# A change to a kernel

A Trainium2 kernel in raw Bass. Each change is traced through the code before it is run; then its result is given, and at the end why.

## The inputs

The reference program's inputs, by name, type and shape:

~~~text
L0_attn_a_x: float32 [16, 512, 128]
L0_attn_a_Wqk: float32 [128, 256]
L0_attn_a_bqk: float32 [256]
L0_attn_a_Wv: float32 [128, 128]
L0_attn_a_bv: float32 [128]
L0_attn_a_Wn: float32 [128, 16]
L0_attn_a_bn: float32 [16]
L0_attn_a_Wo: float32 [128, 128]
L0_attn_a_bo: float32 [128]
L0_attn_b_wq: float32 [128, 128]
L0_attn_b_bq: float32 [128]
L0_attn_b_wk: float32 [128, 128]
L0_attn_b_bk: float32 [128]
L0_attn_b_wv: float32 [128, 128]
L0_attn_b_bv: float32 [128]
L0_attn_b_wo: float32 [128, 128]
L0_attn_b_bo: float32 [128]
L0_ffn_router_w: float32 [128, 16]
L0_ffn_gate_w: float32 [16, 128, 128]
L0_ffn_up_w: float32 [16, 128, 128]
L0_ffn_down_w: float32 [16, 128, 128]
~~~

## The kernel

This version passes the check below. Parts that the changes do not touch are left out, as marked.

~~~python
from contextlib import ExitStack
import concourse.bass as bass
from concourse import mybir
F32 = mybir.dt.float32
BF16 = mybir.dt.bfloat16
I32 = mybir.dt.int32
U32 = mybir.dt.uint32
ALU = mybir.AluOpType
ACT = mybir.ActivationFunctionType
AX = mybir.AxisListType
P = 128
D = 128
H = 16
DH = D // H
GH = 4
NG = H // GH
E = 16
K = 2
B = 16
SEQ = 512
TB = SEQ // P
T = B * SEQ
NT = T // P
CAP = -(-T * K * 5 // (E * 4))
UT = 2
UR = UT * P
SPAN = K * CAP + UR
GU = 2
GT = GU * UT
NX = 4
HALFB = B // 2
FIRST = (0, HALFB, 0, HALFB)
LAST = (HALFB, B, HALFB, B)
END = (HALFB, B, B + HALFB, 2 * B)
UNITS = -(-(HALFB * SEQ * K // UR + E - 1) // (GU * NX)) * GU * NX
GRP = UNITS // GU
DUMMY = E * SPAN
UNSENT = DUMMY + UR
ZROW = UNITS * UR
MID = B // 2
TOPU = 6
QG = P // NG
# ... lines 43 to 49 left out
SCALE = float(DH) ** -0.5
CALLS = B + 3
LNMAX = -(-K * CAP // UR)
def build(nc, w, out):
    ctx = ExitStack()
    with ctx:
        def sb(name, shape, dt=F32):
            return ctx.enter_context(nc.sbuf_tensor(name, shape, dt))
# ... lines 58 to 64 left out
        ybufA = nc.dram_tensor("ybufA", [ZROW + P, D], F32).ap()
        ybufB = nc.dram_tensor("ybufB", [ZROW + P, D], F32).ap()
# ... lines 67 to 70 left out
        slots = sb("slots", [P, NT * K], I32)
# ... lines 72 to 85 left out
        cols = sb("cols", [P, 7])
# ... lines 87 to 93 left out
        before = sb("before", [P, P], BF16)
# ... lines 95 to 131 left out
        oneh = sb("oneh", [P, TB, K, E], BF16)
        ohnew = sb("ohnew", [P, K * E])
        ohsum = sb("ohsum", [P, K * E], BF16)
        rkoh = sb("rkoh", [P, TB * K, E])
        rank = sb("rank", [P, TB, K])
        keep = sb("keep", [P, TB, K])
        sbase = sb("sbase", [P, TB, K])
        soff = sb("soff", [P, TB, K])
        sval = sb("sval", [P, TB, K])
# ... lines 141 to 147 stand in the diff
        cnt = sb("cnt", [P, K, E])
        ntok = sb("ntok", [P, E])
        over = sb("over", [P, E, LNMAX])
        ntile = sb("ntile", [P, E])
        tend = sb("tend", [P, E])
        tstart = sb("tstart", [P, E])
        rowofs = [sb(f"rowof{h}", [P, E]) for h in range(2)]
        past = sb("past", [P, E])
        reached = sb("reached", [P, E])
# ... lines 157 to 165 left out
        shift = sb("shift", [P, NT * K])
# ... lines 167 to 171 left out
        tableA = sb("tableA", [1, 2 * UNITS], I32)
        tableB = sb("tableB", [1, 2 * UNITS], I32)
        table = (tableA, tableB)
        tails = sb("tails", [1, E], I32)
# ... lines 176 to 208 left out
        ainv = sb("ainv", [P, 1])
        cxm = sb("cxm", [P, P])
        cwo = sb("cwo", [P, D])
        pair = [ctx.enter_context(nc.psum_tensor(f"pair{i}", [P, 2, 512], F32)) for i in range(RING)]
        bank = [pb(f"bank{i}") for i in range(2)] + [pair[i // 2][:, i % 2, :] for i in range(2 * RING)]
        names = ("w_in w_in2 vm_zero consts1 consts2 consts3 headof_done qbias_done ms0 ms1 wnr x_in0 x_in1 bias_added " + " ".join(f"{k}_{n}" for k in ("att", "ffn") for n in "xn_ready tp_done xT_ready".split()) + " stats moments rs rs_pool rstd_ready "
                 ""
                 "x1_ready logits_done lmax_done lsub_done lexp_done lsum_done linv_done top_done topi_done topf_done oneh_done "
# ... lines 217 to 223 stand in the diff
                 "cw_done ainv_done cw_ready bo_done x_out settled xnf_free fetched")
        s = {n: sem(n) for n in names.split()}
        def rs_before(call):
            return 11 * min(call, CALLS + 2) + 2 * max(call - CALLS - 2, 0)
        block = ctx.enter_context(nc.Block())
        def tiles_of(b):
            return bass.ds(b * TB, TB)
        x_b = w["x"].rearrange("b (t p) d -> b p t d", p=P)
# ... lines 232 to 236 left out
        def each_batch(eng, body):
# ... lines 238 to 242 left out
            body(B - 2, B // 2 - 1, 0, fetch=False)
            body(B - 1, B // 2 - 1, 1, next=False, fetch=False)
        def each_batch_b(eng, body):
            body(0, 0, 0, last=False, before=False)
            body(1, 0, 1, before=False)
# ... lines 248 to 250 left out
            body(B - 2, B // 2 - 1, 0, fetch=False)
            body(B - 1, B // 2 - 1, 1, next=False, fetch=False)
        def each_four(eng, body):
            body(0, 0, 0, 0, last=False, before=False)
            body(1, 0, 1, 1, before=False)
# ... lines 256 to 258 left out
            body(B - 2, B // 2 - 1, 0, 2, fetch=False)
            body(B - 1, B // 2 - 1, 1, 3, next=False, fetch=False)
        def clear_tails(eng, seg, experts):
            eng.wait_ge(s["tables"], 2 * seg + 1)
            for e in experts:
                row = eng.value_load(tails[0:1, e:e + 1], min_val=0, max_val=DUMMY - UR)
                eng.dma_start(disp[seg % 2][bass.ds(row, UR), :].rearrange("(p a) d -> p (a d)", a=UT),
                              zeros[:, :]).then_inc(s["zeroed"], 16)
        def second(g):
            return g % B >= HALFB
        def nth_second(g):
            return g // B * HALFB + g % B - HALFB
        def weights_of(eng, seg, g, count):
            at = g * GU + UNITS
            return nc.values_load_multi_w_load_instructions(
                table[seg % 2][0:1, at:at + count * GU], engines=[eng], min_val=0, max_val=E - 1)[1]
        @block.sync
        def _(sp):
            for h in range(2):
                sp.sem_inc(s[f"y_out{h}"], AHEAD)
            for dst, src in ((a_wq[:, :], w["a_Wqk"][:, 0:D]), (a_wk[:, :], w["a_Wqk"][:, D:2 * D]),
                             (a_wkv[:, 0:D], w["a_Wqk"][:, D:2 * D]), (a_wkv[:, D:2 * D], w["a_Wv"]),
                             (a_wn[:, :], w["a_Wn"]), (a_wo[:, :], w["a_Wo"]),
                             (cols[:, 0:1], w["a_bqk"][0:D].rearrange("(p a) -> p a", a=1)),
                             (cols[:, 1:2], w["a_bqk"][D:2 * D].rearrange("(p a) -> p a", a=1)),
                             (cols[:, 5:6], w["a_bnr"].rearrange("(p a) -> p a", a=1)),
# ... lines 285 to 296 left out
            for dst, src in ((f_w[:, :, 0:D], w["f_gate"].rearrange("e d h -> d e h")),
# ... lines 298 to 301 left out
                             (cols[:, 3:4], w["b_bq"].rearrange("(p a) -> p a", a=1)),
                             (cols[:, 4:5], w["b_bk"].rearrange("(p a) -> p a", a=1)),
                             (cols[:, 6:7], w["b_bv"].rearrange("(p a) -> p a", a=1)),
# ... lines 305 to 312 left out
            for y in ybuf:
                sp.dma_start(y[ZROW:ZROW + P, :], zeros[:, 0:D]).then_inc(s["zeroed"], 16)
# ... lines 315 to 318 left out
            def load(seg, g):
# ... lines 320 to 324 left out
                for u in range(GU):
                    sp.dma_start(xe[seg % 2][r][:, UT * u:UT * (u + 1), :], disp[seg % 2][bass.ds(rows[u], UR), :].rearrange(
# ... lines 327 to 341 left out
            def experts(seg):
                def store(g):
                    sp.wait_ge(s["y_ready"], g + 2 + seg * GRP)
                    at = g * GU * UR
                    sp.dma_start(ybuf[seg % 2][at:at + GU * UR, :].rearrange("(u p a) d -> p u (a d)", p=P, a=UT),
# ... lines 347 to 362 left out
            for i in range(B):
                sp.wait_ge(s["combined"], i + 1 + B)
# ... lines 365 to 367 left out
        def _(pool):
# ... lines 369 to 375 left out
            pool.memset(before[:, :], 1.0)
# ... lines 377 to 381 left out
            for k in range(K):
                pool.memset(ksign[:, :, k], 2.0 * k - 1.0)
                pool.memset(kbase[:, :, k], float(CAP - 1 + k - UNSENT)).then_inc(s["ms0"], 1)
# ... lines 385 to 389 left out
            pool.affine_select(out=before[:, :], in_=before[:, :], compare_op=ALU.is_ge, fill=0.0, base=-1,
# ... lines 391 to 410 left out
            def send(g, i, h):
                pool.wait_ge(s["slots_ready"], g + 1)
                area = disp[second(g)]
                if g == HALFB:
                    pool.wait_ge(s["zeroed"], 16 * (4 + E))
                for j in range(TB):
                    for k in range(K):
                        pool.indirect_dma_start(
                            out=area, out_offset=bass.IndirectOffsetOnAxis(ap=sli[h][:, K * j + k:K * j + k + 1], axis=0),
                            in_=xnf[h][:, j, :], in_offset=None, bounds_check=DUMMY - 1, oob_is_err=False,
                        ).then_inc(s[f"sent{h}"], 16)
            def places(b, g, h):
                cols = slice(b * TB * K, (b + 1) * TB * K)
                pool.wait_ge(s["rk_done"], g + 2)
# ... lines 425 to 429 left out
                else:
                    pool.tensor_scalar(keep[:, :, :], rank[:, :, :], float(CAP), None, ALU.is_lt)
# ... lines 432 to 434 left out
                pool.tensor_tensor(sgo[:, :, :], sbase[:, :, :], soff[:, :, :], ALU.add).then_inc(s["sgo_done"], 1)
                pool.tensor_tensor(wts[:, cols].rearrange("p (t k) -> p t k", k=K), topw[:, :, :], keep[:, :, :], ALU.mult)
                pool.wait_ge(s["sgo_done"], g + 1)
                pool.tensor_tensor(sval[:, :, :], sgo[:, :, :], keep[:, :, :], ALU.mult).then_inc(s["sval_done"], 1)
                pool.tensor_copy(expt[:, cols].rearrange("p (t k) -> p t k", k=K), topf[:, :, :])
                pool.wait_ge(s["sval_done"], g + 1)
                pool.tensor_scalar(sli[h][:, :].rearrange("p (t k) -> p t k", k=K), sval[:, :, :], float(UNSENT), None,
                                   ALU.add).then_inc(s["slots_ready"], 1)
                pool.tensor_scalar(sent_at[:, cols].rearrange("p (t k) -> p t k", k=K), sval[:, :, :], float(UNSENT), None,
                                   ALU.add).then_inc(s["w_ready"], 1)
            def sent(i, h):
# ... lines 446 to 457 stand in the diff
                xb = xs[:, tiles_of(b), :]
                pool.tensor_tensor(xb, xb, row[:, :].unsqueeze(1).to_broadcast([P, TB, D]), ALU.add).then_inc(s["bias_added"], 1)
            pool.wait_ge(s["w_in"], 16 * 13)
            def copies(seg, g):
                at = seg * GRP + g
                if g == 0:
                    pool.wait_ge(s["tables"], 2 * (seg + 1))
                    pool.wait_ge(s["w_in2"], 16 * 11)
                if at >= NX:
                    pool.wait_ge(s["y_done"], at - NX + 1)
                ex = weights_of(mybir.EngineType.Pool, seg, g, 1)
                for u in range(GU):
                    last = pool.tensor_copy(unit_w[g % NX][:, u, :], f_w[:, bass.ds(ex[u], 1), :].rearrange("p a n -> p (a n)"))
# ... lines 471 to 479 left out
            def attention_a(b, u, h, last=True, next=True, fetch=True, before=True):
# ... lines 481 to 484 left out
                if not next:
# ... lines 486 to 490 left out
                if before:
# ... lines 492 to 507 left out
            fetch(0, 0)
            fetch(1, 1)
# ... lines 510 to 514 left out
            def key_differences(n, k):
                pool.wait_ge(s["bkT_ready"], n + 1)
                pool.tensor_tensor(kTs[k][:, SEQ:], kTs[k][:, 0:HALF], kTs[k][:, HALF:SEQ], ALU.subtract).then_inc(s["kdiff_done"], 1)
            def normed(b, n, dst, kind, q, call):
                pool.wait_ge(s["rstd_ready"], call + 1)
                at = slice(q * TB, q * TB + TB)
                pool.tensor_tensor(dst[:, :, :], xs[:, tiles_of(b), :], mv[:, at, 0:1].to_broadcast([P, TB, D]),
                                   ALU.subtract).then_inc(s[kind + "_scaled"], 1)
                pool.wait_ge(s[kind + "_scaled"], n - B + 1)
                pool.tensor_tensor(dst[:, :, :], dst[:, :, :], rstd[:, at].unsqueeze(2).to_broadcast([P, TB, D]),
                                   ALU.mult).then_inc(s[kind + "_xn_ready"], 1)
            def newton(call, W):
                at = 11 * (call - CALLS - 2)
                pool.wait_ge(s["rs"], rs_before(call) + 2)
                for r in range(3):
                    y, z = lny[r % 2], (lny[1 - r % 2] if r < 2 else rstd)
                    if r:
                        pool.wait_ge(s["rs_pool"], at + 4 * r)
                    pool.tensor_tensor(lnt[:, 0:W], y[:, 0:W], y[:, 0:W], ALU.mult).then_inc(s["rs_pool"], 1)
                    pool.wait_ge(s["rs_pool"], at + 4 * r + 1)
                    pool.tensor_tensor(lnu[:, 0:W], lnt[:, 0:W], lnh[:, 0:W], ALU.mult).then_inc(s["rs_pool"], 1)
                    pool.wait_ge(s["rs_pool"], at + 4 * r + 2)
                    pool.tensor_scalar(lnt[:, 0:W], lnu[:, 0:W], 1.5, None, ALU.add).then_inc(s["rs_pool"], 1)
                    pool.wait_ge(s["rs_pool"], at + 4 * r + 3)
                    last = pool.tensor_tensor(z[:, 0:W], lnt[:, 0:W], y[:, 0:W], ALU.mult)
                    last.then_inc(s["rs_pool" if r < 2 else "rstd_ready"], 1)
            def body(b, u, h, x, last=True, next=True, fetch_=True, before=True):
                if not next:
                    for g in range(NX):
                        copies(2, g)
                if fetch_:
                    if b + 2 == HALFB:
                        stored(1)
# ... lines 548 to 559 stand in the diff
                    normed(b - 1, b - 1 + B, xnf[1 - h], "ffn", 0, b + 2 + CALLS)
                if fetch_:
                    normed(b + 2, b + 2 + B, xnb[(x + 2) % 4], "att", int(last), b + 2 + CALLS)
            normed(0, B, xnb[0], "att", 0, CALLS)
            normed(1, B + 1, xnb[1], "att", 0, CALLS + 1)
            key_differences(0, 0)
            each_four(pool, lambda b, u, h, x, last=True, next=True, fetch=True, before=True: body(b, u, h, x, last, next, fetch, before))
            selected_rows(B - 1)
            places(B - 2, 2 * B - 2, 0)
# ... lines 569 to 575 left out
            fetch(B, 0)
            fetch(B + 1, 1)
            for b in range(2, B):
                if b == HALFB:
                    stored(3)
                fetch(B + b, b % 2)
        @block.scalar
        def _(act):
# ... lines 584 to 586 left out
            act.activation(cols[:, 2:3], cols[:, 5:6], ACT.Copy, scale=-1.0).then_inc(s["wnr"], 1)
# ... lines 588 to 591 left out
            def apply_norm(b, n, dst, kind, q, call):
# ... lines 593 to 595 left out
                for j in range(TB):
                    at = q * TB + j
                    last = act.activation(dst[:, j, :], xs[:, b * TB + j, :], ACT.Identity, bias=nmr[:, at:at + 1],
                                          scale=rstd[:, at:at + 1])
# ... lines 600 to 604 left out
            def log_scale(b):
                act.wait_ge(s["n_done"], b + 1)
                act.activation(einv[:, :], bank[3][:, :], ACT.Exp, bias=cols[:, 2:3], scale=-1.0).then_inc(s["einv_ready"], 1)
            def keys_turns(b, h):
                act.wait_ge(s["k_done"], b + 1)
                act.activation(kTs[h][:, 0:SEQ], bank[3][:, :], ACT.Identity, bias=cols[:, 1:2]).then_inc(s["kT_ready"], 1)
# ... lines 611 to 617 left out
            def attention_a(b, u, h, last=True, next=True, fetch=True, before=True):
                if before:
# ... lines 620 to 622 left out
                if next:
                    turned(b + 1, "att", xnT, bank[3])
                    log_scale(b + 1)
                if next:
# ... lines 627 to 630 left out
                if fetch:
# ... lines 632 to 640 left out
            def experts(seg, pieces=None):
# ... lines 642 to 650 left out
                def copies(g, ex):
                    act.wait_ge(s["y_done"], base + g - NX + 1)
                    for u in range(GU):
                        last = act.activation(unit_w[g % NX][:, u, :], f_w[:, bass.ds(ex[u], 1), :].rearrange("p a n -> p (a n)"),
# ... lines 655 to 674 left out
            def masked_q(n, k, turns=range(GH)):
                if 0 in turns:
                    act.wait_ge(s["bproj_done"], 2 * n + 1)
                for j in turns:
                    last = act.activation(apart[k][:, j, :], bank[0][:, :], ACT.Identity, bias=qbias[:, j:j + 1],
                                          scale=inturn[:, j:j + 1])
                if GH - 1 in turns:
                    last.then_inc(s["qm_ready"], 1)
            def keys(n, k):
                act.wait_ge(s["bproj_done"], 2 * n + 2)
                act.activation(kTs[k][:, 0:SEQ], bank[0][:, :], ACT.Identity, bias=cols[:, 4:5]).then_inc(s["bkT_ready"], 1)
# ... lines 686 to 704 left out
                    act.activation(rel[n % RING][:, q, :], pair[n % RING][:, q, HALF:SEQ], ACT.Relu).then_inc(s["relu_done"], 1)
            def body(b, u, h, x, last=True, next=True, fetch=True, before=True):
                for n in range(PAIRS):
                    first_half_above(b, n)
                    if last and n == 3:
                        largest(b - 1)
                    if before and n == 5:
                        turned(b - 2 + B, "ffn", xfT)
                    if next and n == 7:
# ... lines 714 to 726 stand in the diff
                    if last and n == 21:
                        context_x(b - 1)
            def start_b(g):
                if g == 2:
                    act.wait_ge(s["qbias_done"], 1)
                    act.wait_ge(s["vout_done"], 1)
                    act.activation(voutb[:, :], bank[1][:, 0:D], ACT.Copy).then_inc(s["voutb_done"], 1)
                if g == 12:
                    turned(B, "att", xnT)
                if g == 13:
                    masked_q(0, 0, range(2))
                if g == 14:
                    masked_q(0, 0, range(2, GH))
# ... lines 740 to 764 left out
        def _(dve):
            dve.sem_inc(s["y_ready"], 1)
            dve.sem_inc(s["rk_done"], 1)
            dve.wait_ge(s["consts2"], 1)
            dve.tensor_reduce(headof[:, :], headpos[:, :, :], AX.X, ALU.add).then_inc(s["headof_done"], 1)
            dve.wait_ge(s["headof_done"], 1)
            dve.tensor_reduce(inturn[:, :], headof[:, :].rearrange("p (g j) -> p j g", j=GH), AX.X,
                              ALU.add).then_inc(s["consts3"], 1)
# ... lines 773 to 793 left out
            def first_guess(call, W):
                dve.wait_ge(s["moments"], call + 1)
                dve.tensor_scalar(lnv[:, 0:W], mv[:, 0:W, 1], EPS, None, ALU.add).then_inc(s["rs"], 1)
                dve.tensor_scalar(lnh[:, 0:W], mv[:, 0:W, 1], EPS, -0.5, ALU.add, ALU.mult)
                dve.wait_ge(s["rs"], rs_before(call) + 1)
                dve.tensor_scalar(lny[0][:, 0:W].bitcast(I32), lnv[:, 0:W].bitcast(I32), -0.5, float(0x5f3759df),
                                  ALU.mult, ALU.add).then_inc(s["rs"], 1)
            def newton(call, W, steps):
                for r in steps:
# ... lines 803 to 808 left out
                    dve.scalar_tensor_tensor(out=z[:, 0:W], in0=lnu[:, 0:W], scalar=1.5, in1=y[:, 0:W],
                                             op0=ALU.add, op1=ALU.mult).then_inc(s["rs"], 1)
# ... lines 811 to 827 left out
            def route_max(g, at):
                lg = at[:, 0:TB * E].rearrange("p (t e) -> p t e", e=E)
# ... lines 830 to 834 left out
            def route_best(g):
# ... lines 836 to 839 left out
                dve.tensor_reduce(lsum[:, :], lexp[:, :, :], AX.X, ALU.add).then_inc(s["lsum_done"], 1)
# ... lines 841 to 859 left out
            def route_counts(g):
                dve.wait_ge(s["oneh_done"], g + 1)
                dve.tensor_reduce(ohnew[:, :], oneh[:, :, :, :].rearrange("p t k e -> p (k e) t"), AX.X,
                                  ALU.add).then_inc(s["ohnew_done"], 1)
                dve.scalar_tensor_tensor(out=sbase[:, :, :], in0=topf[:, :, :], scalar=float(SPAN), in1=kbase[:, :, :],
                                         op0=ALU.mult, op1=ALU.add).then_inc(s["sbase_done"], 1)
                if second(g):
# ... lines 867 to 869 left out
                    dve.tensor_reduce(left[:, :, :].rearrange("p t k -> p (t k)"), leftoh[:, :, :], AX.X,
                                      ALU.add).then_inc(s["lefts"], 1)
# ... lines 872 to 876 left out
            def route_ranks(g, at):
                dve.wait_ge(s["rank_done"], g + 1)
                dve.tensor_tensor(rkoh[:, :, :], at[:, P:2 * P].rearrange("p (t e) -> p t e", e=E),
                                  oneh[:, :, :, :].rearrange("p t k e -> p (t k) e"), ALU.mult).then_inc(s["rkoh_done"], 1)
                dve.wait_ge(s["ohnew_done"], g + 1)
                dve.tensor_tensor(ohsum[:, :], ohsum[:, :], ohnew[:, :], ALU.add).then_inc(s["ohsum_done"], 1)
                dve.wait_ge(s["rkoh_done"], g + 1)
                dve.tensor_reduce(rank[:, :, :].rearrange("p t k -> p (t k)"), rkoh[:, :, :], AX.X, ALU.add).then_inc(s["rk_done"], 1)
            dve.wait_ge(s["w_in"], 16 * 13)
            def scaled_q(b, h):
                dve.wait_ge(s["einv_ready"], b + 1)
                dve.wait_ge(s["q_done"], b + 1)
                dve.scalar_tensor_tensor(out=qTs[h][:, :], in0=bank[0][:, :], scalar=cols[:, 0:1], in1=einv[:, :],
                                         op0=ALU.add, op1=ALU.mult).then_inc(s["qT_ready"], 1)
            def k_and_v(b, h, half):
                dve.wait_ge(s["kv_done"], 2 * b + half + 1)
                dve.tensor_tensor(toks[h][:, 2 * half:2 * half + 2, :], bank[3][:, :].rearrange("p (t n) -> p t n", t=2),
                                  a_kvb[:, :].unsqueeze(1).to_broadcast([P, 2, 2 * D]), ALU.add).then_inc(s["tok_ready"], 1)
# ... lines 895 to 905 left out
            def residual_a(b):
# ... lines 907 to 909 left out
                dve.tensor_tensor(xb, xb, bank[0][:, :].rearrange("p (t d) -> p t d", t=TB), ALU.add).then_inc(s["x1_ready"], 1)
                dve.wait_ge(s["x1_ready"], b + 1)
            def attention_a(b, u, h, last=True, next=True, fetch=True, before=True):
                call = b + 2
                W = TB * (int(last) + int(fetch))
                if fetch:
# ... lines 916 to 921 left out
                if before:
# ... lines 923 to 933 left out
                if before:
# ... lines 935 to 938 left out
                if before:
# ... lines 940 to 943 left out
                if next:
# ... lines 945 to 948 left out
                if next:
# ... lines 950 to 953 left out
                if next:
# ... lines 955 to 961 left out
            def link(ins):
                links[0] += 1
                ins.then_inc(s["tb"], 1)
                dve.wait_ge(s["tb"], links[0])
            def table_counts(seg, at):
                new = at[:, 0:K * E].rearrange("p (k e) -> p k e", k=K)
                dve.wait_ge(s["counts_done"], seg + 1)
                if seg % 2:
                    link(dve.tensor_tensor(cnt[:, :, :], new, capleft[:, :, :], ALU.min))
                else:
                    link(dve.tensor_scalar(cnt[:, :, :], new, float(CAP), None, ALU.min))
                dve.memset(ohsum[:, :], 0.0)
                dve.tensor_tensor(tailf[:, :], ebase[:, :], cnt[:, 1, :], ALU.add)
                link(dve.tensor_tensor(ntok[:, :], cnt[:, 0, :], cnt[:, 1, :], ALU.add))
                if seg % 2 == 0:
                    dve.tensor_scalar(capleft[:, :, :], cnt[:, :, :], -1.0, float(CAP), ALU.mult, ALU.add)
                link(dve.tensor_tensor(over[:, :, :], ntok[:, :].unsqueeze(2).to_broadcast([P, E, LNMAX]),
                                       mstep[:, :].unsqueeze(1).to_broadcast([P, E, LNMAX]), ALU.is_gt))
                dve.tensor_copy(tails[0:1, :], tailf[0:1, :]).then_inc(s["tables"], 1)
            def table_starts(seg):
                rowof = rowofs[seg % 2]
                tc = unitcol[:, 0:1].to_broadcast([P, E])
                link(dve.tensor_reduce(ntile[:, :], over[:, :, :], AX.X, ALU.add))
                link(dve.tensor_tensor_scan(tend[:, :], ones[:, 0:E], ntile[:, :], 0.0, ALU.mult, ALU.add))
                link(dve.tensor_tensor(tstart[:, :], tend[:, :], ntile[:, :], ALU.subtract))
                dve.tensor_tensor(past[:, :], tc, tend[:, :], ALU.is_ge)
                dve.tensor_tensor(reached[:, :], tc, tstart[:, :], ALU.is_ge)
                link(dve.scalar_tensor_tensor(out=rowof[:, :], in0=tstart[:, :], scalar=float(-UR), in1=ebase[:, :],
                                              op0=ALU.mult, op1=ALU.add))
            def table_rows(seg):
                rowof = rowofs[seg % 2]
                dve.tensor_tensor(here[:, :], reached[:, :], past[:, :], ALU.subtract)
                dve.tensor_reduce(texp[:, :], past[:, :], AX.X, ALU.add)
                link(dve.tensor_tensor(rowof[:, :], rowof[:, :], cnt[:, 0, :], ALU.subtract))
                dve.tensor_reduce(hsum[:, :], here[:, :], AX.X, ALU.add)
                dve.tensor_scalar(texpc[:, :], texp[:, :], float(E - 1), None, ALU.min)
                dve.tensor_scalar(tlin[:, :], unitcol[:, :], float(UR), float(-DUMMY), ALU.mult, ALU.add)
                link(dve.tensor_tensor(toff[:, :], here[:, :], rowof[:, :], ALU.mult))
                dve.tensor_reduce(toffs[:, :], toff[:, :], AX.X, ALU.add)
                link(dve.tensor_tensor(tlin2[:, :], tlin[:, :], hsum[:, :], ALU.mult))
                link(dve.scalar_tensor_tensor(out=trow[:, :], in0=tlin2[:, :], scalar=float(DUMMY), in1=toffs[:, :],
                                              op0=ALU.add, op1=ALU.add))
            def table_copy(seg, at):
                dve.wait_ge(s["table_done"], seg + 1)
                dve.tensor_copy(table[seg % 2][0:1, :], at[0:1, 0:2 * UNITS]).then_inc(s["tables"], 1)
            def table_slots(seg, part=range(3)):
                rowof = rowofs[seg % 2]
                cols = slice(FIRST[seg] * TB * K, LAST[seg] * TB * K)
                n = (LAST[seg] - FIRST[seg]) * TB * K
                if 0 in part:
                    dve.wait_ge(s["w_ready"], END[seg])
                    link(dve.tensor_tensor(whose[:, 0:n, :], expt[:, cols].unsqueeze(2).to_broadcast([P, n, E]),
                                           eiota[:, :].unsqueeze(1).to_broadcast([P, n, E]), ALU.is_equal))
                if 1 in part:
                    link(dve.tensor_tensor(whose[:, 0:n, :], whose[:, 0:n, :], rowof[:, :].unsqueeze(1).to_broadcast([P, n, E]),
                                           ALU.mult))
                if 2 in part:
                    dve.tensor_scalar(kept[:, cols], sent_at[:, cols], float(DUMMY), None, ALU.is_lt)
                    link(dve.tensor_reduce(shift[:, cols], whose[:, 0:n, :], AX.X, ALU.add))
# ... lines 1021 to 1027 stand in the diff
            for half in range(2):
                k_and_v(0, 0, half)
            dve.wait_ge(s["x_in1"], 16)
            norm(1, 1)
            each_batch_b(dve, attention_a)
            def experts(seg, pieces=None):
                base, G = seg * GRP, GRP
                def hidden(g):
                    h = g % 2
# ... lines 1037 to 1039 left out
                def y_copy(g):
                    h = g % 2
                    dve.wait_ge(s["y_done"], g + 1 + base)
                    dve.wait_ge(s[f"y_out{h}"], AHEAD + (base + g) // 2 * 16)
                    dve.tensor_copy(ye[h][:, :, :].rearrange("p j d -> p (j d)"), bank[7][:, :]).then_inc(s["y_ready"], 1)
                for g in range(G):
                    hidden(g)
                    if g:
                        y_copy(g - 1)
# ... lines 1049 to 1056 stand in the diff
                    last = dve.scalar_tensor_tensor(out=xb, in0=yg[h][:, K * j + k, :],
                                                    scalar=wts[:, bass.ds((b * TB + j) * K + k, 1)], in1=xb,
                                                    op0=ALU.mult, op1=ALU.add)
                if TB - 1 in tiles:
                    last.then_inc(done, 1)
            def add_first(b, h):
                dve.wait_ge(s[f"got{h}"], (b // 2 + 1) * 16 * TB * K)
                add_choice(b, h, 0, s["comb0"])
            def add_second(b, h):
                dve.wait_ge(s["comb0"], b + 1)
                add_choice(b, h, 1, s["combined"])
            def chain_a(g):
# ... lines 1069 to 1090 left out
                    route_counts(b)
                if g == 8:
                    route_ranks(b, bank[0])
                if g == 9:
                    table_counts(1, bank[1])
                if g == 10:
                    table_starts(1)
                    table_rows(1)
                if g == 11:
# ... lines 1100 to 1108 stand in the diff
                if 16 <= g < 19:
                    table_slots(1, (g - 16,))
            def start_b(g):
                if g in (5, 10):
                    add_first(g // 5 - 1, g // 5 - 1)
                if g in (6, 11):
                    add_second(g // 5 - 1, g // 5 - 1)
                if g == 7:
                    dve.wait_ge(s["combined"], 1)
# ... lines 1118 to 1122 left out
                if g == 12:
                    dve.wait_ge(s["voutb_done"], 1)
                    dve.wait_ge(s["combined"], 2)
# ... lines 1126 to 1133 left out
            def largest(b, h, n):
                t, j, a = n // (H // 2), n % (H // 2) // 2, n % 2
                for q in range(2):
                    dve.wait_ge(s["relu_done"], 2 * (b * PAIRS + n) + q + 1)
                    head = (2 * a + q) * GH + j
                    dve.tensor_tensor_reduce(out=rel[n % RING][:, q, :], in0=pair[n % RING][:, q, 0:HALF], in1=rel[n % RING][:, q, :],
                                             scale=1.0, scalar=LOWEST, op0=ALU.add, op1=ALU.max,
# ... lines 1141 to 1156 left out
            def selected_q(b):
                dve.wait_ge(s["qsel_done"], b + 1)
                dve.scalar_tensor_tensor(out=qsel[:, :].rearrange("p (h u) -> p h u", h=H),
                                         in0=bank[1][:, 0:P].rearrange("p (h u) -> p h u", h=H), scalar=cols[:, 3:4],
                                         in1=headof[:, :].unsqueeze(2).to_broadcast([P, H, SLOTU]), op0=ALU.add,
# ... lines 1162 to 1172 left out
            def context_out(b):
                dve.wait_ge(s["cw_done"], b + 1)
                dve.wait_ge(s["ainv_done"], b + 1)
                dve.scalar_tensor_tensor(out=cwo[:, :], in0=bank[1][:, 0:D], scalar=ainv[:, 0:1], in1=voutb[:, :],
                                         op0=ALU.mult, op1=ALU.add).then_inc(s["cw_ready"], 1)
            def residual(b):
                dve.wait_ge(s["bias_added"], b + B + 1)
                dve.wait_ge(s["bo_done"], b + 1)
                xb = xs[:, tiles_of(b), :]
                dve.tensor_tensor(xb, xb, bank[1][:, :].rearrange("p (t d) -> p t d", t=TB), ALU.add).then_inc(s["x1_ready"], 1)
                dve.wait_ge(s["x1_ready"], b + B + 1)
# ... lines 1184 to 1191 stand in the diff
                        table_starts(2)
                    if b == MID + 2 and n == 2:
                        table_rows(2)
                    if b == MID + 2 and n == 30:
                        table_copy(2, bank[0])
                    if last and n == 4:
                        top_queries(b - 1)
                    if before and n == 7:
                        route_max(b - 2 + B, bank[1])
                    if last and n == 9:
                        selections(b - 1)
                    if before and n == 10:
                        route_best(b - 2 + B)
                        route_which(b - 2 + B)
                    if before and n == 11:
                        route_choice(b - 2 + B)
                        route_counts(b - 2 + B)
                    if last and n == 13:
                        selected_q(b - 1)
                    if last and n == 15:
                        selected_max(b - 1)
                    if fetch and n == 17:
# ... lines 1214 to 1220 stand in the diff
                    if last and n == 25:
                        context_out(b - 1)
                    if fetch and n in (20, 24):
                        fetched_stats(b, n == 24)
                    if fetch and n == 26:
                        fetched_aggregates(b)
                    if last and n == 27:
                        residual(b - 1)
                    if last and n == 28:
# ... lines 1230 to 1237 left out
            def fetched_stats(b, second):
                q = TB * (b > 0)
                if not second:
                    dve.wait_ge(s["combined"], b + 3)
# ... lines 1242 to 1258 left out
            def pieces(g):
# ... lines 1260 to 1286 left out
                if g == 14:
                    route_top(b + B)
                if g == 15:
                    route_ranks(b + B, bank[1])
                if g == 16:
                    table_counts(3, bank[0])
                if g == 17:
                    table_starts(3)
# ... lines 1295 to 1303 stand in the diff
                    dve.wait_ge(s[f"got{h}"], ((B + b) // 2 + 1) * 16 * TB * K)
                    add_choice(b, h, 0, s["comb0"], range(TB))
# ... lines 1306 to 1313 stand in the diff
                    table_slots(3, (g,))
                if g >= 5 and (g - 5) % 3 < 2 and (g - 5) // 3 < EARLY:
                    add_all((g - 5) // 3, ((g - 5) % 3,))
            experts(2, pieces)
            experts(3, second_pieces)
            for b in range(EARLY, B):
                add_all(b)
        @block.tensor
        def _(pe):
# ... lines 1323 to 1327 left out
            def logits(g, lg):
                pe.wait_ge(s["ffn_xT_ready"], g + 1)
# ... lines 1330 to 1332 left out
            def ranks(g, lg):
                pe.wait_ge(s["oneh_done"], g + 1)
                KE = K * E
                rk = lg[:, P:2 * P]
                pe.matmul(rk.rearrange("p (t n) -> p t n", n=KE), onesb[:, :],
                          ohsum[:, :].unsqueeze(1).to_broadcast([P, TB, KE]), start=True, stop=False)
                for j in range(TB - 1):
                    pe.matmul(lg[:, P + (j + 1) * KE:2 * P].rearrange("p (t n) -> p t n", n=KE), onesb[:, :],
                              oneh[:, j, :, :].rearrange("p k e -> p (k e)").unsqueeze(1).to_broadcast([P, TB - 1 - j, KE]),
                              start=False, stop=False)
                pe.matmul(rk, before[:, :], oneh[:, :, :, :].rearrange("p t k e -> p (t k e)"), start=False,
                          stop=True).then_inc(s["rank_done"], 1)
# ... lines 1345 to 1347 left out
            def project_n(b):
                pe.wait_ge(s["att_xT_ready"], b + 1)
                pe.matmul(bank[3][:, :], a_wnr[:, :], xnT[:, :], start=True, stop=True).then_inc(s["n_done"], 1)
            def project_q(b):
                pe.matmul(bank[0][:, :], a_wq[:, :], xnT[:, :], start=True, stop=True).then_inc(s["q_done"], 1)
            def project_k(b):
                pe.wait_ge(s["einv_ready"], b + 1)
                pe.matmul(bank[3][:, :], a_wk[:, :], xnT[:, :], start=True, stop=True).then_inc(s["k_done"], 1)
# ... lines 1356 to 1365 left out
            def scores_a(b, h, c, first):
                if not (first and c == 0):
                    pe.wait_ge(s["pT_ready"], b * UA + NG * c)
                for g in range(NG):
                    at = slice(QG * g, QG * (g + 1))
                    pe.matmul(bank[4 + g][:, :].rearrange("p (j t) -> p j t", j=GH), kTs[h][at, c * P:(c + 1) * P],
                              apart[h][at, :, c * P:(c + 1) * P], start=True, stop=True).then_inc(s["sc_done"], 1)
# ... lines 1373 to 1379 left out
            def values(b, h, c):
# ... lines 1381 to 1386 left out
                for j in range(GH):
                    for g in range(NG):
                        at = QG * g
                        last = pe.matmul(bank[1][at:at + QG, c * P:(c + 1) * P], vm[:, c, j * P + at:j * P + at + QG],
# ... lines 1391 to 1399 left out
            def attention_a(b, u, h, last=True, next=True, fetch=True, before=True):
# ... lines 1401 to 1406 left out
                if next:
                    turn(b + 1, "att", xna, bank[3])
                if last:
                    if before:
# ... lines 1411 to 1422 left out
                if next:
# ... lines 1424 to 1426 left out
                if before:
                    pe.wait_ge(s["x1_ready"], b)
                    ranks(b - 2, bank[0])
                values(b, h, 1)
                if next:
                    if before:
                        pe.wait_ge(s["rk_done"], b)
                    elif last:
                        pe.wait_ge(s["x1_ready"], b)
                    project_q(b + 1)
                    project_k(b + 1)
                scores_a(b, h, 3, not last)
                state(b, h, 2)
                if next:
                    project_kv(b + 1, 0)
                values(b, h, 2)
                if next:
                    project_kv(b + 1, 1)
                if last:
                    if next:
                        pe.wait_ge(s["qT_ready"], b + 2)
                    else:
                        pe.wait_ge(s["rk_done"], b)
                    turn(b - 1, "ffn", xnf[1 - h])
                    logits(b - 1, bank[0])
            def counts(seg, at):
# ... lines 1453 to 1459 stand in the diff
            turn(0, "att", xna, bank[3])
            project_n(0)
            project_q(0)
            project_k(0)
            for half in range(2):
                project_kv(0, half)
            each_batch_b(pe, attention_a)
            values(B - 1, 1, TB - 1)
# ... lines 1468 to 1508 left out
            def chain_a(g):
# ... lines 1510 to 1513 left out
                if g == 2:
                    pe.wait_ge(s["x1_ready"], B)
                    ranks(b - 1, bank[0])
                if g == 4:
                    pe.wait_ge(s["rk_done"], B)
# ... lines 1519 to 1521 left out
                if g == 8:
                    pe.wait_ge(s["lsub_done"], B)
                    ranks(b, bank[0])
# ... lines 1525 to 1529 left out
            def project_q(n):
                pe.wait_ge(s["att_xT_ready"], n + B + 1)
                pe.matmul(bank[0][:, :], b_wq[:, :], xnT[:, :], start=True, stop=True).then_inc(s["bproj_done"], 1)
            def project_k(n):
                pe.wait_ge(s["qm_ready"], n + 1)
                pe.matmul(bank[0][:, :], b_wk[:, :], xnT[:, :], start=True, stop=True).then_inc(s["bproj_done"], 1)
            def scores(b, h, n, first):
                t, j, a = n // (H // 2), n % (H // 2) // 2, n % 2
                for q in range(2):
# ... lines 1539 to 1542 left out
                    at = slice(QG * (2 * a + q), QG * (2 * a + q + 1))
                    pe.matmul(pair[n % RING][:, q, :], apart[h][at, j, t * P:(t + 1) * P], kTs[h][at, HALF:],
# ... lines 1545 to 1588 left out
            def body(b, u, h, x, last=True, next=True, fetch=True, before=True):
                pe.wait_ge(s["bkT_ready"], b + 1)
                pe.wait_ge(s["kdiff_done"], b + 1)
                for n in range(PAIRS):
                    scores(b, h, n, not last)
                    if last and n == 3:
                        if before:
                            pe.wait_ge(s["rk_done"], b + B - 1)
# ... lines 1597 to 1601 left out
                    if before and n == 5:
                        pe.wait_ge(s["mTs_done"], b)
                        turn(b - 2 + B, "ffn", xnf[h])
                    if before and n == 7:
                        logits(b - 2 + B, bank[1])
                    if next and n == 7:
                        if before:
                            pe.wait_ge(s["ffn_xT_ready"], b + B - 1)
                        elif last:
                            pe.wait_ge(s["mTs_done"], b)
                        turn(b + 1 + B, "att", xnb[(x + 1) % 4])
                    if last and n == 9:
# ... lines 1614 to 1647 stand in the diff
                            table_rows(2, bank[0])
            def start_b(g):
                if g == 1:
                    pe.wait_ge(s["vbias_done"], 1)
                    pe.matmul(bank[1][:, 0:D], vbias[:, :], b_wo[:, :], start=True, stop=True).then_inc(s["vout_done"], 1)
                if g == 12:
                    turn(B, "att", xnb[0])
                if g == 13:
                    project_q(0)
                if g == 15:
                    project_k(0)
# ... lines 1659 to 1661 left out
            def pieces(g):
                b = B - 1
                if g == 0:
                    pe.wait_ge(s["rk_done"], 2 * B - 1)
# ... lines 1666 to 1677 left out
                if g == 5:
                    turn_exp(b)
                    ranks(b - 1 + B, bank[0])
# ... lines 1681 to 1688 left out
                if g == 12:
                    pe.wait_ge(s["rk_done"], 2 * B)
# ... lines 1691 to 1694 left out
                if g == 15:
                    ranks(b + B, bank[1])
# ... lines 1697 to 1723 left out
~~~

## The check

Each version is built for the chip and then run in the instruction-level simulator with its race detector on. The run must end, and the outputs must be finite and agree with the reference within bounds. A version can fail by a data race, a semaphore race, a deadlock, NaN or inf, wrong values, a read of memory that it has not written, or a refusal by the build. The simulator fills memory that was never written with NaN and refuses most reads of bytes that still belong to an earlier tile.

## Change 1, to the kernel above

~~~diff
--- before.py
+++ after.py
@@ -141,7 +141,6 @@
         past_cap = sb("past_cap", [P, TB, K])
         sgo = sb("sgo", [P, TB, K])
         sli = [sb(f"sli{h}", [P, TB * K], I32) for h in range(2)]
-        slg = [sb(f"slg{h}", [P, TB * K], I32) for h in range(2)]
         vmyg = sb("vmyg", [P, TB * GH * (D + DH)])
         vm = vmyg[:, :].rearrange("p (t x) -> p t x", t=TB)
         yg = [vmyg[:, h * TB * K * D:(h + 1) * TB * K * D].rearrange("p (j d) -> p j d", d=D) for h in range(2)]
@@ -217,7 +216,7 @@
                  "rank_done rkoh_done rk_done ohnew_done ohsum_done keep_done sbase_done soff_done sval_done sgo_done slots_ready "
                  "w_ready sent0 sent1 counts_done tb table_done tables zeroed stored_all "
                  "xe_in0 xe_in1 xe_tp xeT_ready unit_w_ready gu_done silu_done hid_done y_done y_ready xe_in2 xe_in3 y_out0 y_out1 "
-                 "slg_ready got0 got1 comb0 combined "
+                 "slots_in got0 got1 comb0 combined "
                  "n_done q_done k_done kv_done einv_ready qT_ready turns_ready kT_ready lefts past_done stats2 unit_w_act tok_ready vm_ready pv_done sc_done pT_ready state_done stm_ready ctxT_ready o_done "
                  "bproj_done qm_ready bkT_ready selrow_done xsel_done att_scaled ffn_scaled xselq_ready xctx_done xctx_ready bsc_done relu_done bmax_done kdiff_done vbias_done vout_done voutb_done mT_done mTs_done m8_done m8i_done m8f_done idg_done "
                  "idx_done idc_done sel_done qsel_done qsel_ready att_done amax_done aneg_done aexp_done aeT_done aeT_ready cx_done cx_ready "
@@ -446,12 +445,16 @@
                 pool.wait_ge(s[f"sent{h}"], (i + 1) * 16 * TB * K)
                 pool.sem_inc(s["xnf_free"], 1)
             def fetch(g, h):
-                pool.wait_ge(s["slg_ready"], g + 1)
+                if g % HALFB in range(2):
+                    pool.wait_ge(s["slots_in"], g // HALFB + 1)
+                if g > 1:
+                    pool.wait_ge(s["combined"], g - 1)
                 settle(pool)
+                at = (g % B) * TB * K
                 for j in range(TB * K):
                     pool.indirect_dma_start(
                         out=yg[h][:, j, :], out_offset=None, in_=ybuf[second(g)],
-                        in_offset=bass.IndirectOffsetOnAxis(ap=slg[h][:, j:j + 1], axis=0),
+                        in_offset=bass.IndirectOffsetOnAxis(ap=slots[:, at + j:at + j + 1], axis=0),
                     ).then_inc(s[f"got{h}"], 16)
             def add_bias(b, g, row):
                 pool.wait_ge(s["att_xn_ready"], g + 1)
@@ -548,12 +551,13 @@
                     fetch(b + 2, h)
                 if last:
                     selected_rows(b - 1)
-                if next:
-                    key_differences(b + 1, 1 - h)
                 add_bias(b, b + B, b_bo)
                 if before:
                     places(b - 2, b - 2 + B, h)
                     send(b - 2 + B, u - 1 + B // 2, h)
+                if next:
+                    key_differences(b + 1, 1 - h)
+                if before:
                     sent(u - 1 + B // 2, h)
                 newton(b + 2 + CALLS, TB * (last + fetch_))
                 if last:
@@ -714,13 +718,13 @@
                         turned(b + 1 + B, "att", xnT)
                     if before and n == 9:
                         route_exp(b - 2 + B)
-                    if next and 9 <= n < 13:
-                        masked_q(b + 1, 1 - h, range(n - 9, n - 8))
+                    if next and 18 <= n < 22:
+                        masked_q(b + 1, 1 - h, range(n - 18, n - 17))
                     if last and n == 11:
                         selected_x(b - 1)
                     if last and n == 17:
                         selected_exp(b - 1)
-                    if next and n == 18:
+                    if next and n == 24:
                         keys(b + 1, 1 - h)
                     if last and n == 19:
                         turned_exp(b - 1)
@@ -1021,7 +1025,7 @@
                     link(dve.scalar_tensor_tensor(out=shift[:, cols], in0=sent_at[:, cols], scalar=float(-ZROW),
                                                   in1=shift[:, cols], op0=ALU.add, op1=ALU.subtract))
                     link(dve.tensor_tensor(shift[:, cols], shift[:, cols], kept[:, cols], ALU.mult))
-                    link(dve.tensor_scalar(slots[:, cols], shift[:, cols], float(ZROW), None, ALU.add))
+                    dve.tensor_scalar(slots[:, cols], shift[:, cols], float(ZROW), None, ALU.add).then_inc(s["slots_in"], 1)
             dve.wait_ge(s["x_in0"], 16)
             norm(0, 0)
             scaled_q(0, 0)
@@ -1049,8 +1053,6 @@
                     if pieces:
                         pieces(g)
                 y_copy(G - 1)
-            def indices(b, h):
-                dve.tensor_copy(slg[h][:, :], slots[:, bass.ds(b * TB * K, TB * K)]).then_inc(s["slg_ready"], 1)
             def add_choice(b, h, k, done, tiles=range(TB)):
                 for j in tiles:
                     xb = xs[:, b * TB + j, :]
@@ -1100,9 +1102,6 @@
                     table_copy(1, bank[1])
                 if 12 <= g < 15:
                     table_slots(0, (g - 12,))
-                if g == 15:
-                    indices(0, 0)
-                    indices(1, 1)
                     dve.wait_ge(s["w_in2"], 16 * 11)
                     dve.tensor_scalar(qbias[:, :], inturn[:, :], cols[:, 3:4], None, ALU.mult).then_inc(s["qbias_done"], 1)
                     dve.tensor_scalar(vbias[:, :], block8[:, :], cols[:, 6:7], None, ALU.mult).then_inc(s["vbias_done"], 1)
@@ -1184,8 +1183,6 @@
             def body(b, u, h, x, last=True, next=True, fetch=True, before=True):
                 for n in range(PAIRS):
                     largest(b, h, n)
-                    if fetch and n == 1:
-                        indices(b + 2, h)
                     if b == MID + 1 and n == 30:
                         table_counts(2, bank[0])
                     if b == MID + 2 and n == 1:
@@ -1214,7 +1211,7 @@
                         add_first(b + 2, h)
                     if fetch and n == 19:
                         add_second(b + 2, h)
-                    if before and n == 21:
+                    if before and n == 16:
                         route_ranks(b - 2 + B, bank[0])
                     if last and n == 23:
                         context(b - 1)
@@ -1295,9 +1292,6 @@
                     table_rows(3)
                 if g == 18:
                     table_copy(3, bank[0])
-                if g == 19:
-                    indices(0, 0)
-                    indices(1, 1)
             def add_all(b, parts=range(2)):
                 h = b % 2
                 if 0 in parts:
@@ -1306,8 +1300,6 @@
                 if 1 in parts:
                     dve.wait_ge(s["comb0"], b + B + 1)
                     add_choice(b, h, 1, s["combined"], range(TB))
-                    if b + 2 < B:
-                        indices(b + 2, h)
             EARLY = (GRP - 4) // 3
             def second_pieces(g):
                 if g < 3:
@@ -1453,7 +1445,7 @@
                 pe.wait_ge(s["ohsum_done"], END[seg])
                 pe.matmul(at[:, 0:K * E], onesb[:, :], ohsum[:, :], start=True, stop=True).then_inc(s["counts_done"], 1)
             def table_rows(seg, at):
-                pe.wait_ge(s["tb"], (11, 22, 45, 62)[seg])
+                pe.wait_ge(s["tb"], (11, 22, 43, 59)[seg])
                 for n, src in enumerate((trow, texpc)):
                     last = pe.matmul(at[0:1, n * UNITS:(n + 1) * UNITS], src[:, 0:1], ident[:, 0:UNITS], start=True, stop=True)
                 last.then_inc(s["table_done"], 1)
@@ -1614,34 +1606,37 @@
                         if before:
                             pe.wait_ge(s["lsub_done"], b + B - 1)
                         spread_indices(b - 1)
-                    if next and n == 9:
-                        project_q(b + 1)
                     if last and n == 11:
                         select_x(b - 1, xnb[(x - 1) % 4])
                     if last and n == 13:
                         select_q(b - 1)
+                    if before and n == 14:
+                        if next:
+                            pe.wait_ge(s["att_xT_ready"], b + B + 2)
+                        else:
+                            pe.wait_ge(s["ffn_xT_ready"], b + B - 1)
+                        ranks(b - 2 + B, bank[0])
                     if last and n == 15:
                         selected_scores(b - 1, 1 - h)
                     if next and n == 17:
-                        project_k(b + 1)
+                        if before:
+                            pe.wait_ge(s["rk_done"], b + B)
+                        project_q(b + 1)
                     if last and n == 19:
                         turn_exp(b - 1)
-                    if before and n == 21:
-                        if next:
-                            pe.wait_ge(s["bkT_ready"], b + 2)
-                        else:
-                            pe.wait_ge(s["ffn_xT_ready"], b + B - 1)
-                        ranks(b - 2 + B, bank[0])
                     if last and n == 21:
                         context_x(b - 1, xnb[(x - 1) % 4])
                     if last and n == 23:
                         context(b - 1)
+                    if next and n == 23:
+                        project_k(b + 1)
                     if last and n == 25:
                         context_out(b - 1)
                     if last and n == 27:
                         scatter_context(b - 1)
                     if b in (MID + 1, MID + 2) and n == 29:
                         pe.wait_ge(s["rk_done"], b + B)
+                        pe.wait_ge(s["bkT_ready"], b + 2)
                         if b == MID + 1:
                             counts(2, bank[0])
                         else:
~~~

### Trace

1. The hunks in order:
 - `slg` is removed (two int32 SBUF tiles of [P, 8]).
 - Semaphore `slg_ready` becomes `slots_in`.
 - Pool `fetch` waits on `slots_in` and `combined`, and takes its offsets from `slots[:, at + j:at + j + 1]`.
 - Pool `body`: `key_differences` moves behind `send`.
 - ACT: `masked_q` moves from n 9..12 to 18..21, `keys` from 18 to 24.
 - DVE `table_slots`: the last `link` becomes an increment of `slots_in`.
 - DVE: `indices` is removed along with its calls in `chain_a`, `body`, `pieces` and `add_all`. In `chain_a` the header `if g == 15:` goes too.
 - DVE `route_ranks` moves from n 21 to 16.
 - PE `tb` constants become (11, 22, 43, 59).
 - PE `body`: `ranks` moves from 21 to 14, `project_q` from 9 to 17, `project_k` from 17 to 23. A `bkT_ready` wait is added at n 29. All of this touches `bank[0]`.

2. Does `fetch` wait for the right segment? `g // HALFB + 1` gives 1 for g=0,1; 2 for 8,9; 3 for 16,17; 4 for 24,25. `table_slots(seg)` part 2 increments once per segment, with seg order 0,1 in `chain_a`, then 2, then 3. Segment 0 covers batches 0..7, segment 1 8..15. For g=2..7 the earlier wait on the same Pool queue covers the bytes. Columns are `(g % B) * 8`, so g=31 reads 120..127 of 128. The operand is a [P,1] int32 SBUF slice, like the former one, and its writer is `dve.tensor_scalar(slots[:, cols], ...)`, which carries the increment itself. Closed.

3. Is `yg[h]` free when `fetch(g, h)` writes it? Its last reader is the second addition for fetch g-2 (`add_second` in the first pass, `add_all` in the second), whose increment makes `combined` reach g-1. The code waits exactly for `g - 1`. For g=2 that is 1, for g=16 15, for g=31 30. Both choices are covered, since the second waits on `comb0` and increments after it. For g=0,1 the tile aliases `vm`. `slots_in` 1 comes at g=14 of `chain_a`, inside DVE's experts loop, after DVE has waited for PE products issued behind `values(B - 1, 1, TB - 1)`; MATMULs complete in program order. Closed.

4. Could these waits deadlock? In body b, `fetch(b+2)` needs `combined` ≥ b+1, meaning batch b. DVE adds batch b in body b-2 at n 19, or in `start_b` for 0 and 1. Body 0 needs 1, body 6 needs 7, body 13 needs 14; all are earlier. Closed.

5. Can `slots` be overwritten under a DMA still reading offsets? Segment 2 rewrites columns 0..63, read by fetches 0..7. It needs `w_ready` 24, which DVE reaches only after `add_first` waited for their full `got` counts. Segment 3 rewrites 64..127, and the fetch of 15 was awaited in body 13. Fetches 16..23 read only 0..63. Closed.

6. The `tb` totals. `table_counts` has 3 links, `table_starts` 4, `table_rows` 4, so 11 per segment. `table_slots` had 1+1+4=6 and now has 5. Old: 11, 22, 22+12+11=45, 45+6+11=62, which agrees with the passing constants. New: 22+10+11=43, 43+5+11=59. They match the diff.

7. `chain_a`. With `if g == 15:` gone, the three lines from `dve.wait_ge(s["w_in2"], 16 * 11)` fall under `if 12 <= g < 15:` and run at g=12, 13 and 14. `qbias_done` and `vbias_done` therefore reach 3 instead of 1. The values written are identical each time. Can a reader overlap a rewrite? The readers wait for only ≥1. `start_b` reads `vbias` on PE at g=1 and `qbias` on ACT at g=13, one expert segment later than `chain_a`: GRP is 24 and `chain_a` runs to at least g=18. PE then has waited for hidden activations of later groups, produced by DVE behind g=14, and ACT's `y_done` waits inherit that order. All increments come from one in-order engine. So, with the `link` waits of `table_slots` standing between the three writes on DVE, the repeats are redundant work, not a race. `w_in2` is also awaited by Pool `copies` at its first group, so waiting at g=12 does not block. Closed.

8. `bank[0]` in a middle body, b=5. At n=7 PE turns batch 6 and ACT copies it to `xnT`, `att_xT_ready` 23. At n=14 PE waits `att_xT_ready` ≥ 5+16+2=23, then `ranks(19, bank[0])`. The previous keys were read before `bkT_ready` 6, awaited at body start. DVE at n=16 reads the ranks, and `rk_done` reaches 1+20=21. PE at n=17 waits `rk_done` ≥ b+B=21, then `project_q(6)`. ACT reads in n 18..21, `qm_ready` 7. PE at n=23 runs `project_k`, which waits `qm_ready` ≥ 7. ACT `keys` at n=24 waits `bproj_done` ≥ 14, which is 2·6+2. Every handover has its wait. The banks of `select_x`, `context_x` and `context` are in left-out lines; the printed `selected_q`, `context_out` and `residual` use `bank[1]`.

9. First and last bodies. For b=0 and b=1, `before` is false, so no ranks; `project_q` follows `att_xT_ready`. For b=15, `next` is false: the wait is `ffn_xT_ready` ≥ 30, given by `turned(29, "ffn")` at n=5. `rk_done` then reaches 31, which `pieces(0)` awaits as `2 * B - 1`. At b=9 and 10, n=29, PE waits `rk_done` ≥ 25/26 and `bkT_ready` ≥ 11/12, so the keys are out of the bank before `counts` or `table_rows`. Closed.

10. Is there a cycle among engines? PE at 17 waits for DVE at 16, which needs scores and relu of 16 and `rank_done` from PE at 14. PE issues scores 17 first, and these depend only on an older ring slot. ACT at 18 waits for PE 17; PE 23 waits for ACT 21. PE `context` at 23 needs ACT's work after `masked_q`, which does not wait on PE 23. ACT 24 waits for PE 23. Every edge points backwards.

11. Pool order: `places(b-2)` waits `rk_done` b+B (DVE n 16); `key_differences(b+1)` waits `bkT_ready` b+2 (ACT 24). `fetch`, needed by DVE at n=17, is ahead of both. `newton` comes after both, and the printed DVE body has aggregates at 26 before it. `kdiff_done` is needed only by PE's next body. No cycle.

12. Reuse of `kTs[1 - h]`, `apart[1 - h]` and `xnT`. `selected_scores(b - 1, 1 - h)` at PE n=15 precedes `project_k` at 23, so the keys overwrite comes later. `apart[1-h]` was read by scores of body b-1, before `project_q`. `xnT` is next rewritten after the next body's turn, behind `project_k` on PE. Closed.

13. `rank` is now rewritten at n=16. Can Pool's `places(b-3)` still read it? The ffn normalisation that feeds `turn(b - 2 + B)` at n=5 is issued in Pool body b-1 after those places, whose reads were awaited through `sgo_done`, `sval_done` and the slot sends. Logits and routing of b-2 follow from it, so the order holds.

14. Weighing: no fault is found. The riskiest new access is the write of `yg[h]` by `fetch`, closed by `pool.wait_ge(s["combined"], g - 1)`. The riskiest bank reuse is `project_q` after `ranks`, closed by `pe.wait_ge(s["rk_done"], b + B)`. The triple bias computation looks accidental but harmless. What remains open is the banks of the unprinted selected-row steps. The forecast is a pass.

Verdict before the run: it passes the check (chance of passing: 80 in 100).

### Result

The version passed the check. It also gave the right result on a Trainium2 chip.

## Why change 1 passed

A near version deadlocked:

~~~text
DeadlockException: Deadlock detected!
simulate(): machine quiescent with 55 timeline(s) still parked — deadlock:
  core 0 I-10972: parked on SemWait { wait: SyncWait { sync_type: semaphore, id: 206, ant_name: Some("bsc_done"), wait_mode: sem_ge_imm, wait_value: Some(701), wait_reg: None }, receive_overhead_ns: 8 }
  core 0 I-18545: parked on SemWait { wait: SyncWait { sync_type: semaphore, id: 207, ant_name: Some("relu_done"), wait_mode: sem_ge_imm, wait_value: Some(701), wait_reg: None }, receive_overhead_ns: 7 }
[cut]
~~~

From that version to this one:

~~~diff
--- before.py
+++ after.py
@@ -1446,5 +1446,5 @@
                 pe.matmul(at[:, 0:K * E], onesb[:, :], ohsum[:, :], start=True, stop=True).then_inc(s["counts_done"], 1)
             def table_rows(seg, at):
-                pe.wait_ge(s["tb"], (11, 22, 45, 62)[seg])
+                pe.wait_ge(s["tb"], (11, 22, 43, 59)[seg])
                 for n, src in enumerate((trow, texpc)):
                     last = pe.matmul(at[0:1, n * UNITS:(n + 1) * UNITS], src[:, 0:1], ident[:, 0:UNITS], start=True, stop=True)
~~~

The `slots_in` change replaces the last `link` of `table_slots` with a plain increment, so each segment gives `tb` five increments instead of six. `table_counts`, `table_starts` and `table_rows` give 3, 4 and 4. Segment 2's rows are therefore complete at 22 + 5 + 5 + 11 = 43, and segment 3's at 43 + 5 + 11 = 59. The line `pe.wait_ge(s["tb"], (11, 22, 43, 59)[seg])` asks for exactly these.

The near version keeps 45 and 62. Its message fits: with 32 pairs per body (TB = 4 times H // 2 = 8), `relu_done` 701 is 2·(10·32 + 30) + 1, so body 10, which is `MID + 2`, at n = 30. PE issues scores 29, then enters `table_rows(2, bank[0])` at n = 29 and needs `tb` 45. DVE has given 43 and stands in `largest` at n = 30 before any further link. PE never issues scores 30, so `bsc_done` and `relu_done` stay below 701. The printed part names these two waits; that PE is parked on `tb` follows from the code, as the rest is cut. The wait of 62 was not reached.

The rule, that a wait must not exceed the increments its producer can make before needing the waiter, comes from the code. The new `bank[0]` order is held by `rk_done`, `att_xT_ready`, `qm_ready` and `bkT_ready`.

The trace in hindsight. The forecast was right. Step 6 decided it: 3 + 4 + 4 = 11 links per table, five instead of six in `table_slots`, hence 43 and 59; the recount agrees, and the near version confirms that 45 is out of reach. Steps 2, 4, 8, 9 and 11 also recount correctly. Steps 3 and 7 rested partly on left-out lines, among them what `hidden` and the PE and ACT expert loops wait on; step 10 assumed what PE's `context` needs from ACT. The passes in simulator and on chip show no failure from the repeated bias computation of step 7, nor from the banks of the unprinted selected-row steps that step 14 left open.

To carry over. When a counted link in a chain is turned into an increment of another semaphore, recount every absolute wait on the old semaphore, segment by segment, and check what the producer must wait for before its next increment.
